# Layer-norm scaling moved from the vector engine to the scalar engine, with the edge-setup DMAs, pad fill and order check re-placed around it

A Trainium2 kernel in raw Bass, reviewed for correctness before it was run.

## The reference

~~~python
import numpy as np
import jax
import jax.numpy as jnp
def _softmax(x, axis=-1):
    return jax.nn.softmax(x, axis=axis)
def _gelu(x):
    return jax.nn.gelu(x, approximate=True)
def _silu(x):
    return jax.nn.silu(x)
def _sigmoid(x):
    return jax.nn.sigmoid(x)
def _layernorm(x, axis=-1, eps=1e-05):
    m = jnp.mean(x, axis=axis, keepdims=True)
    v = jnp.var(x, axis=axis, keepdims=True)
    return (x - m) / jnp.sqrt(v + eps)
def _scatter_add(tgt, idx, src, axis=0):
    return tgt.at[idx].add(src)
def _segment_sum(src, seg, n):
    return jax.ops.segment_sum(src, seg, n)
kernel_name = 'mk_gps_d1_gnn_r8_4bd44c'
def setup_inputs(seed: int=0):
    np.random.seed(seed)
    _w = jnp.asarray
    def _rec_inputs():
        import jax
        import jax.numpy as jnp
        _gk = jax.random.key(seed)
        x = -0.0003713 + 1 * jax.random.normal(jax.random.fold_in(_gk, 1), (6250, 256), jnp.float32)
        _s = jax.random.randint(jax.random.fold_in(_gk, 2), (100000,), 0, 6250, jnp.int32)
        _d = jax.random.randint(jax.random.fold_in(_gk, 3), (100000,), 0, 6250, jnp.int32)
        _loop = jnp.arange(6250, dtype=jnp.int32)
        src = jnp.concatenate([_s, _d, _loop])
        dst = jnp.concatenate([_d, _s, _loop])
        _o = jnp.argsort(dst, stable=True)
        src = src[_o]
        dst = dst[_o]
        edge_type_16 = jax.random.randint(jax.random.fold_in(_gk, 12), (206250,), 0, 16, jnp.int32)
        return (x, src, dst, edge_type_16)
    x, src, dst, edge_type_16 = _rec_inputs()
    def _L0_gnn_setup():
        import jax, jax.numpy as jnp
        import numpy as np
        NUM_NODES = 6250
        NUM_RELATIONS = 16
        HIDDEN_DIM = 256
        NUM_EDGES = 100000
        key = jax.random.key(seed)
        k_x, k_ei, k_et, k_wr, k_ws, k_b = jax.random.split(key, 6)
        x = jax.random.normal(k_x, (NUM_NODES, HIDDEN_DIM), dtype=jnp.float32)
        edge_index = jax.random.randint(k_ei, (2, NUM_EDGES), 0, NUM_NODES, dtype=jnp.int64)
        edge_type = jax.random.randint(k_et, (NUM_EDGES,), 0, NUM_RELATIONS, dtype=jnp.int64)
        lim = float(np.sqrt(6.0 / (HIDDEN_DIM + HIDDEN_DIM)))
        W_rel = jax.random.uniform(k_wr, (NUM_RELATIONS, HIDDEN_DIM, HIDDEN_DIM), minval=-lim, maxval=lim, dtype=jnp.float32)
        W_self = jax.random.uniform(k_ws, (HIDDEN_DIM, HIDDEN_DIM), minval=-lim, maxval=lim, dtype=jnp.float32)
        bias = jnp.zeros((HIDDEN_DIM,), dtype=jnp.float32)
        return {'x': x, 'edge_index': edge_index, 'edge_type': edge_type, 'W_rel': W_rel, 'W_self': W_self, 'bias': bias}
    _L0_gnn_all = _L0_gnn_setup()
    _L0_gnn_in = {k: v for k, v in _L0_gnn_all.items() if k in ('W_rel', 'W_self', 'bias')}
    del _L0_gnn_all
    def _L0_mix_setup():
        import math
        import jax, jax.numpy as jnp
        import numpy as np
        EPS_DIV = 1e-07
        EPS_NORM = 1e-12
        def _l2_normalize(x, axis):
            n = jnp.sqrt(jnp.sum(x * x, axis=axis, keepdims=True))
            return x / jnp.maximum(n, EPS_NORM)
        key = jax.random.key(seed)
        ks = jax.random.split(key, 5)
        b, N, C = (8, 512, 256)
        x = jax.random.normal(ks[0], (b, N, C), dtype=jnp.float32)
        W_qkv = jax.random.normal(ks[1], (C, 3 * C), dtype=jnp.float32) * (1.0 / math.sqrt(C))
        b_qkv = jax.random.normal(ks[2], (3 * C,), dtype=jnp.float32) * 0.02
        W_out = jax.random.normal(ks[3], (C, C), dtype=jnp.float32) * (1.0 / math.sqrt(C))
        b_out = jax.random.normal(ks[4], (C,), dtype=jnp.float32) * 0.02
        return {'x': x, 'W_qkv': W_qkv, 'b_qkv': b_qkv, 'W_out': W_out, 'b_out': b_out}
    _L0_mix_all = _L0_mix_setup()
    _L0_mix_in = {k: v for k, v in _L0_mix_all.items() if k in ('W_qkv', 'b_qkv', 'W_out', 'b_out')}
    del _L0_mix_all
    def _L0_ffn_setup():
        import jax, jax.numpy as jnp
        import numpy as np
        B, A = (512, 8)
        IN, OUT = (256, 256)
        SH1, SH2 = (256, 128)
        EH1, EH2 = (128, 64)
        E, TOPK = (4, 2)
        def _shared_mlp(x, W1, b1, W2, b2, W3, b3):
            h = jax.nn.relu(x @ W1 + b1)
            h = jax.nn.relu(h @ W2 + b2)
            return h @ W3 + b3
        def _experts_mlp(x, eW1, eb1, eW2, eb2, eW3, eb3):
            h = jax.nn.relu(jnp.einsum('baf,efh->ebah', x, eW1) + eb1[:, None, None, :])
            h = jax.nn.relu(jnp.einsum('ebah,ehg->ebag', h, eW2) + eb2[:, None, None, :])
            o = jnp.einsum('ebag,ego->ebao', h, eW3) + eb3[:, None, None, :]
            return jnp.moveaxis(o, 0, -1)
        key = jax.random.key(seed)
        ks = jax.random.split(key, 16)
        s = 0.05
        return {'x': jax.random.normal(ks[0], (B, A, IN), jnp.float32), 'sW1': jax.random.normal(ks[1], (IN, SH1), jnp.float32) * s, 'sb1': jnp.zeros((SH1,), jnp.float32), 'sW2': jax.random.normal(ks[2], (SH1, SH2), jnp.float32) * s, 'sb2': jnp.zeros((SH2,), jnp.float32), 'sW3': jax.random.normal(ks[3], (SH2, OUT), jnp.float32) * s, 'sb3': jnp.zeros((OUT,), jnp.float32), 'eW1': jax.random.normal(ks[4], (E, IN, EH1), jnp.float32) * s, 'eb1': jnp.zeros((E, EH1), jnp.float32), 'eW2': jax.random.normal(ks[5], (E, EH1, EH2), jnp.float32) * s, 'eb2': jnp.zeros((E, EH2), jnp.float32), 'eW3': jax.random.normal(ks[6], (E, EH2, OUT), jnp.float32) * s, 'eb3': jnp.zeros((E, OUT), jnp.float32), 'gW': jax.random.normal(ks[7], (IN, E), jnp.float32) * s, 'gb': jnp.zeros((E,), jnp.float32)}
    _L0_ffn_all = _L0_ffn_setup()
    _L0_ffn_in = {k: v for k, v in _L0_ffn_all.items() if k in ('sW1', 'sb1', 'sW2', 'sb2', 'sW3', 'sb3', 'eW1', 'eb1', 'eW2', 'eb2', 'eW3', 'eb3', 'gW', 'gb')}
    del _L0_ffn_all
    return {'x': x, 'src': src, 'dst': dst, 'edge_type_16': edge_type_16, 'L0_gnn_W_rel': _L0_gnn_in['W_rel'], 'L0_gnn_W_self': _L0_gnn_in['W_self'], 'L0_gnn_bias': _L0_gnn_in['bias'], 'L0_mix_W_qkv': _L0_mix_in['W_qkv'], 'L0_mix_b_qkv': _L0_mix_in['b_qkv'], 'L0_mix_W_out': _L0_mix_in['W_out'], 'L0_mix_b_out': _L0_mix_in['b_out'], 'L0_ffn_sW1': _L0_ffn_in['sW1'], 'L0_ffn_sb1': _L0_ffn_in['sb1'], 'L0_ffn_sW2': _L0_ffn_in['sW2'], 'L0_ffn_sb2': _L0_ffn_in['sb2'], 'L0_ffn_sW3': _L0_ffn_in['sW3'], 'L0_ffn_sb3': _L0_ffn_in['sb3'], 'L0_ffn_eW1': _L0_ffn_in['eW1'], 'L0_ffn_eb1': _L0_ffn_in['eb1'], 'L0_ffn_eW2': _L0_ffn_in['eW2'], 'L0_ffn_eb2': _L0_ffn_in['eb2'], 'L0_ffn_eW3': _L0_ffn_in['eW3'], 'L0_ffn_eb3': _L0_ffn_in['eb3'], 'L0_ffn_gW': _L0_ffn_in['gW'], 'L0_ffn_gb': _L0_ffn_in['gb']}
def reference(x, src, dst, edge_type_16, L0_gnn_W_rel, L0_gnn_W_self, L0_gnn_bias, L0_mix_W_qkv, L0_mix_b_qkv, L0_mix_W_out, L0_mix_b_out, L0_ffn_sW1, L0_ffn_sb1, L0_ffn_sW2, L0_ffn_sb2, L0_ffn_sW3, L0_ffn_sb3, L0_ffn_eW1, L0_ffn_eb1, L0_ffn_eW2, L0_ffn_eb2, L0_ffn_eW3, L0_ffn_eb3, L0_ffn_gW, L0_ffn_gb):
    import jax
    import jax.numpy as jnp
    def _L0_gnn_ref(x, edge_index, edge_type, W_rel, W_self, bias):
        import jax, jax.numpy as jnp
        import numpy as np
        NUM_NODES = 6250
        NUM_RELATIONS = 16
        HIDDEN_DIM = 256
        NUM_EDGES = 100000
        xw = jnp.einsum('nd,rdh->nrh', x, W_rel)
        src = edge_index[0]
        dst = edge_index[1]
        messages = xw[src, edge_type]
        agg = jax.ops.segment_sum(messages, dst, num_segments=NUM_NODES)
        out = agg + x @ W_self + bias
        return jax.nn.relu(out)
    def _L0_mix_ref(x, W_qkv, b_qkv, W_out, b_out):
        import math
        import jax, jax.numpy as jnp
        import numpy as np
        EPS_DIV = 1e-07
        EPS_NORM = 1e-12
        def _l2_normalize(x, axis):
            n = jnp.sqrt(jnp.sum(x * x, axis=axis, keepdims=True))
            return x / jnp.maximum(n, EPS_NORM)
        b, N, C = x.shape
        qkv = x @ W_qkv + b_qkv
        q, k, v = jnp.split(qkv, 3, axis=2)
        q = q - jnp.mean(q, axis=2, keepdims=True)
        k = k - jnp.mean(k, axis=2, keepdims=True)
        q2 = q * q
        k2 = k * k
        q2s = jnp.sum(q2, axis=2, keepdims=True)
        k2s = jnp.sum(k2, axis=2, keepdims=True)
        k2 = _l2_normalize(k2 / (k2s + EPS_DIV), axis=-2)
        q2 = _l2_normalize(q2 / (q2s + EPS_DIV), axis=-1)
        kv = jnp.einsum('bnc,bnd->bcd', k2, v)
        t2 = jnp.einsum('bnc,bcd->bnd', q2, kv) / math.sqrt(N)
        attn = v + t2
        return attn @ W_out + b_out
    def _L0_ffn_ref(x, sW1, sb1, sW2, sb2, sW3, sb3, eW1, eb1, eW2, eb2, eW3, eb3, gW, gb):
        import jax, jax.numpy as jnp
        import numpy as np
        B, A = (512, 8)
        IN, OUT = (256, 256)
        SH1, SH2 = (256, 128)
        EH1, EH2 = (128, 64)
        E, TOPK = (4, 2)
        def _shared_mlp(x, W1, b1, W2, b2, W3, b3):
            h = jax.nn.relu(x @ W1 + b1)
            h = jax.nn.relu(h @ W2 + b2)
            return h @ W3 + b3
        def _experts_mlp(x, eW1, eb1, eW2, eb2, eW3, eb3):
            h = jax.nn.relu(jnp.einsum('baf,efh->ebah', x, eW1) + eb1[:, None, None, :])
            h = jax.nn.relu(jnp.einsum('ebah,ehg->ebag', h, eW2) + eb2[:, None, None, :])
            o = jnp.einsum('ebag,ego->ebao', h, eW3) + eb3[:, None, None, :]
            return jnp.moveaxis(o, 0, -1)
        all_out = _experts_mlp(x, eW1, eb1, eW2, eb2, eW3, eb3)
        shared = _shared_mlp(x, sW1, sb1, sW2, sb2, sW3, sb3)
        gates = jax.nn.softmax(x @ gW + gb, axis=-1)
        topv, topi = jax.lax.top_k(gates, TOPK)
        topw = jax.nn.softmax(topv, axis=-1)
        sel = jnp.take_along_axis(all_out, topi[:, :, None, :], axis=-1)
        gated = jnp.sum(sel * topw[:, :, None, :], axis=-1)
        return shared + gated
    edge_index = jnp.stack([src, dst])
    xn = _layernorm(x, axis=-1)
    x = x + _L0_gnn_ref(xn, edge_index, edge_type_16, L0_gnn_W_rel, L0_gnn_W_self, L0_gnn_bias) + _L0_mix_ref(xn[None], L0_mix_W_qkv, L0_mix_b_qkv, L0_mix_W_out, L0_mix_b_out)[0]
    x = x + _L0_ffn_ref(_layernorm(x, axis=-1)[None], L0_ffn_sW1, L0_ffn_sb1, L0_ffn_sW2, L0_ffn_sb2, L0_ffn_sW3, L0_ffn_sb3, L0_ffn_eW1, L0_ffn_eb1, L0_ffn_eW2, L0_ffn_eb2, L0_ffn_eW3, L0_ffn_eb3, L0_ffn_gW, L0_ffn_gb)[0]
    return x
_drawn_inputs = setup_inputs
def setup_inputs(seed=0):
    import zlib
    import numpy as np
    out = dict(_drawn_inputs(seed))
    spreads = {'L0_gnn_bias': (0.0, 0.491),
     'L0_ffn_sb1': (0.0, 2.0),
     'L0_ffn_sb2': (0.0, 0.8),
     'L0_ffn_sb3': (0.0, 0.367),
     'L0_ffn_eb1': (0.0, 0.8),
     'L0_ffn_eb2': (0.0, 0.8),
     'L0_ffn_eb3': (0.0, 0.516),
     'L0_ffn_gb': (0.0, 0.8)}
    factors = {'L0_mix_b_out': 8.0,
     'L0_ffn_eW1': 5.64,
     'L0_ffn_eW2': 4.906,
     'L0_ffn_eW3': 3.939,
     'L0_ffn_gW': 3.75,
     'L0_ffn_sW1': 3.101}
    for name, (base, spread) in spreads.items():
        noise = np.random.default_rng([zlib.crc32(name.encode()), seed]).standard_normal(out[name].shape)
        drawn = base * np.exp(spread * noise) if base else spread * noise
        out[name] = jnp.asarray(drawn.astype(out[name].dtype))
    for name, factor in factors.items():
        out[name] = (out[name] * factor).astype(out[name].dtype)
    return out
~~~

## The kernel before

This version passed the check below.

Parts that the change does not touch are left out, as marked.

~~~python
from contextlib import ExitStack
from math import ceil, floor, sqrt
import numpy as np
import concourse.bass as bass
from concourse import mybir
from concourse.alu_op_type import AluOpType as ALU
F32 = mybir.dt.float32
F16 = mybir.dt.float16
I32 = mybir.dt.int32
ACT = mybir.ActivationFunctionType
AX = mybir.AxisListType
P = 128
D = 256
H = D // P
R = 16
N = 6250
E = 206250
T = -(-N // P)
TAIL = N - (T - 1) * P
NP = T * P
GN = 128
GT = P // GN
NG = T * GT
PAIRS = GN * R
DEG = E / N
FWD, BWD = 18, 17
BLOCKS = FWD + BWD
CAP = BLOCKS * P
HALF = FWD * P
HALVES = 2 * T
MASKED = HALF - 5 * P
FAR = 2.0 ** 20
TB = GT * BLOCKS
BANK_N = 32
ROWS, ROW = 110, E // 110
FETCH = E // 75
EPAD = E + CAP
PADDST = 8191
PAD_EDGES = ceil((NP - N) * DEG)
SCALE = 64.0
EPS_LN, EPS_DIV, EPS_NORM = 1e-5, 1e-7, 1e-12
Z = 4.3
CH = 7
XBUFS = TBUFS = 4
NEB = -(-E // P)
RH = R // 4
REL_LOADS = H * R // RH
MS = 3
L1 = 1 + -(-(T - 1) // MS)
PS = 3
J2 = (T - L1) // 2
EX, EH1, EH2 = 4, 128, 64
BIAS = 4 * D + EX
POST_C = 16 + P * H + 1 + P
RB = 5
OH = 12
U_AT = 3
AHEAD = 8
MSLOT = TB // MS
PSLOT = 2 * TB // PS
PE_AT = ((0, 1, 3, 10, 12, 17), (0, 9, 10, 16, 18, 21), (0, 9, 10, 16, 18, 21))
ACT_AT = ((1, 2, 5, 5, 7, 8, 13), (2, 9, 11, 12, 13, 14, 19), (2, 9, 11, 12, 13, 14, 19))
DVE_AT = ((0, 2, 4, 6, 8, 10, 14, 18), (1, 4, 10, 11, 14, 16, 20, 22), (1, 4, 10, 11, 14, 16, 20, 22))
# ... lines 64 to 70 left out
GP_FWD, GP_BWD = 0, FWD + 1
GP_HALF = GN // 8
# ... lines 73 to 82 left out
WIN = windows()
W16_ACT_AT = (12, 14)
WMAX = max(hi - lo for lo, hi in WIN) * R
QUARTERS = GN // BANK_N
IN_QUARTER = [[b for b, (lo, hi) in enumerate(WIN) if lo < (q + 1) * BANK_N and hi > q * BANK_N]
              for q in range(QUARTERS)]
FIRST = [bs[0] for bs in IN_QUARTER]
LAST = [bs[-1] for bs in IN_QUARTER]
assert FIRST[2] > LAST[0] + 1 and FIRST[3] > LAST[1] + 1 and FIRST[0] == 0 and LAST[3] == TB - 1
def build(nc, x, src, dst, etype, w_rel, w_self, g_bias, w_qkv, b_qkv, w_out, b_out, s_w1, s_b1,
# ... lines 93 to 95 left out
    with ctx:
        def sb(name, shape, dt=F32):
            return ctx.enter_context(nc.sbuf_tensor(name, shape, dt))
        def sem(name):
            return ctx.enter_context(nc.semaphore(name))
        table = nc.dram_tensor("table", (NP, 2 * D), F16).ap()
        sums_t = nc.dram_tensor("sums_t", (2 * NG * PAIRS, 2 * D), F16).ap()
        sums_d = nc.dram_tensor("sums_d", (NG * PAIRS, D), F32).ap()
        xnt_d = nc.dram_tensor("xnt_d", (T, P, 2 * D), F16).ap()
        q2nt_d = nc.dram_tensor("q2nt_d", (T, P, D), F32).ap()
        u_d = nc.dram_tensor("u_d", (T, P, D), F32).ap()
        src_p = nc.dram_tensor("src_p", (EPAD,), I32).ap()
        dst_p = nc.dram_tensor("dst_p", (EPAD,), I32).ap()
        typ_p = nc.dram_tensor("typ_p", (EPAD,), I32).ap()
# ... lines 110 to 162 left out
        def chunk(flat, width):
            return flat.rearrange("p (a b) -> p a b", b=width)
        xc = [chunk(ring_f[:, j * CH * D:(j + 1) * CH * D], D) for j in range(XBUFS)]
        ring_h = ring[:, :, :].rearrange("p a b -> p (a b)")
        s_h, s_h2 = (own[:, :, :, :].rearrange("p a b c -> p (a b c)") for own in (s_hi, s_lo))
        work_h = work[:, 12:12 + CH, :].rearrange("p a b -> p (a b)").bitcast(F16)
        tabc = [chunk(own, 2 * D) for own in (ring_h[:, 2 * XBUFS * CH * D:2 * (XBUFS + 1) * CH * D],
                                              s_h[:, 0:2 * CH * D], s_h2[:, 0:2 * CH * D], work_h)]
        work_f = work[:, :, :].rearrange("p a b -> p (a b)")
        rows = work_f[0:ROWS, 0:ROW].bitcast(I32)
        steps = hot[:, :, :].rearrange("p a b -> p (a b)")[0:ROWS, 0:ROW]
        assert ROW <= 12 * D and (XBUFS + 1) * CH <= TB
        wr_f = wr[:, :, :, :, :].rearrange("p a b c d -> p (a b c d)").bitcast(F32)
        src_w, dst_w, typ_w, srcf_w = (wr_f[0:HALVES, j * FETCH:(j + 1) * FETCH] for j in range(4))
        src_g, dst_g, typ_g = (own[:, 0:HALF].bitcast(I32) for own in (src_w, dst_w, typ_w))
        key_g, srcf_g = typ_w[:, 0:HALF], srcf_w[:, 0:HALF]
        places = wr_f[:, 4 * FETCH:4 * FETCH + HALF - MASKED]
        wstage = (work[:, 12:12 + RH, :], work[:, 12 + RH:12 + 2 * RH, :])
        st = sb("st", [P, CH, 6])
        mv = sb("mv", [P, 2, CH, 2])
        rstd = sb("rstd", [P, 2, CH])
        heads = sb("heads", [P, 1], I32)
        ec = sb("ec", [P, 8])
        ei = sb("ei", [P, 2], I32)
        rfb = sb("rfb", [ROWS, HALVES])
        half_c = sb("half_c", [P, 8])
        win = sb("win", [P, 4, FWD])
        bad = sb("bad", [P, 4])
        wvt_s = work[:, 2:4, :]
        wo_s = work[:, 4:6, :]
        wq_s = work[:, 6:12, :].rearrange("p (h c) d -> p h (c d)", h=H)
        bv_col = sb("bv_col", [P, H])
        bvb = sb("bvb", [P, H, P])
        bvo_b = sb("bvo_b", [P, D])
        pcol = sb("pcol", [P, 8])
        carrier = sb("carrier", [P, 1])
        flag = sb("flag", [1, 1], I32)
        flag_f = sb("flag_f", [1, 1])
        gp_i = sb("gp_i", [P, 5], I32)
        gp_f = sb("gp_f", [P, 3])
        gp_rows = ring[:, 0, :]
        gp_was, gp_new = ring_f[:, D:2 * D], ring_f[:, 2 * D:3 * D]
        gp_same = ring[:, 3, 0:P]
        gp_earlier = ring_f[:, 4 * D:4 * D + P]
        gp_keys = ring_f[:, 4 * D + P:5 * D]
        gp_parts = ring[:, 6:8, :]
        gp_left = ring_f[:, 8 * D:9 * D]
        banks = [ctx.enter_context(nc.psum_tensor(f"bank{i}", [P, 512], F32)) for i in range(8)]
        GB = banks[4]
        B5, B6, B7 = banks[5:8]
        names = """search_in consts_in x_in0 x_in1 x_in2 x_in3 weights_in mixing_in bias_in rel_in0 rel_in1 pad_made edges_pad
            rows_in next_in tail_in order_done ln_done sd_ready xn_ready hi_ready lo_ready tab_out0 tab_out1 tab_out2 tab_out3 rf_ready rf_wide
            row_ready row_got start_ready spans_ready places_made edges_got edges_kf srcf_ready turned turned_k turned_s prep_dve
            prep_act rel_lo mixw_pe idx_ready keys_ready hot_ready blocks_used hi_done lo_done w_done xg_in
            u_half u_ready u_out bias_parts batches bad_ready flag_sum flag_ready gp_clear gp_in0 gp_in1 gp_in2
            gp_key gp_wide gp_made gp_got gp_sum gp_new gp_out gp_row_in gp_row_made gp_row_out gp_done dve_g
            m_qtc m_q_out m_qt m_q2 m_q4 m_nb m_q2n m_sum m_in m_turned m_xnt m_xnt_out m_k m_k2 m_k2n m_k4
            m_used m_xn m_xh w16_ready w16_hi w16_lo mix_dve mix_act mix_pe p_in p_sd p_mix p_x1 p_ln p_xn2 p_xt
            p_xtc p_log p_h1s p_h1e p_h1 p_max p_exp p_gmax p_exp2 p_w5 p_wt p_wtc p_wb p_l2 p_h2 p_h2g p_l3
            p_out out_done dve_c dve_c2 dve_p dve_m""".split()
        s = {n: sem(n) for n in names}
        x_in, tab_out, rel_in = ([s[f"{n}{buf}"] for buf in range(k)]
                                 for n, k in (("x_in", XBUFS), ("tab_out", TBUFS), ("rel_in", 2)))
        got = [sem(f"got{i}") for i in range(TB // RB)]
        block = ctx.enter_context(nc.Block())
        def chunk_rows(c):
            return slice(c * CH * P, (c + 1) * CH * P)
        def turned_part(k):
            return [(o, (4 * k, min(4, n - 4 * k))) for o, n in enumerate((FWD, BWD))]
        NC_P = T // CH
        STORES = [len(range(buf, NC_P, TBUFS)) for buf in range(TBUFS)]
        LAST_P, LAST_J = divmod(N - (NC_P - 1) * CH * P, CH)
        SPRAY = LAST_P // 16 * 16
        LAST_X = (NC_P - 1) % XBUFS
        assert HALF <= FETCH and ROW <= FETCH and E % FETCH == 0 and E - BWD * P + PAD_EDGES > E - FETCH
        assert NC_P == 7 and T % CH == 0 and 96 <= SPRAY < LAST_P < P and LAST_J
        ENDING = BWD * P - PAD_EDGES
        @block.sync
        def _(sp):
            sp.dma_start(ident[:, :], c_ident).then_inc(s["search_in"], 16)
            sp.dma_start(group_c[:, :], c_group).then_inc(s["search_in"], 16)
            sp.dma_start(rows, dst.rearrange("(r c) -> r c", c=ROW)).then_inc(s["rows_in"], 16)
            def ln_in(c):
                own, first = xc[c % XBUFS], c * CH * P
                if c < NC_P - 1:
                    sp.dma_start(own, x[first:first + CH * P, :].rearrange("(p j) d -> p j d", j=CH))\
                      .then_inc(x_in[c % XBUFS], 16)
                    return
                sp.wait_ge(s["pad_made"], 1)
                for p0, p1 in ((0, SPRAY), (SPRAY, LAST_P)):
                    sp.dma_start(own[p0:p1, :, :], x[first + p0 * CH:first + p1 * CH, :]
                                 .rearrange("(p j) d -> p j d", j=CH)).then_inc(x_in[c % XBUFS], 16)
                sp.dma_start(own[LAST_P:LAST_P + 1, 0:LAST_J, :],
                             x[first + LAST_P * CH:N, :].rearrange("(p j) d -> p j d", p=1))\
                  .then_inc(x_in[c % XBUFS], 16)
            def ln_out(c):
                sp.wait_ge(s["lo_ready"], c + 1)
                if c + XBUFS < NC_P:
                    ln_in(c + XBUFS)
                sp.dma_start(table[c * CH * P:(c + 1) * CH * P, :].rearrange("(p j) d -> p j d", j=CH),
                             tabc[c % TBUFS]).then_inc(tab_out[c % TBUFS], 16)
            ln_in(0)
            ln_in(1)
            with nc.allow_non_contiguous_dma(reason="the first edge of each row"):
                sp.dma_start(heads[0:ROWS - 1, :], dst.rearrange("(r c) -> r c", c=ROW)[1:ROWS, 0:1])\
                  .then_inc(s["next_in"], 16)
            for k, (own, full) in enumerate(((dst_g, dst), (src_g, src), (typ_g, etype))):
                sp.dma_start(own[HALVES - 1:HALVES, 0:ENDING], full[E - ENDING:E].rearrange("(a c) -> a c", a=1))\
                  .then_inc(s["tail_in"], 16)
                sp.dma_start(own[HALVES - 1:HALVES, ENDING:HALF], c_pad[k:k + 1, 0:HALF - ENDING])\
                  .then_inc(s["tail_in"], 16)
            ln_in(2)
            ln_in(3)
            for c in range(NC_P):
                ln_out(c)
            sp.dma_start(post_c[:, :], c_post).then_inc(s["consts_in"], 16)
            def rel_load(k):
                h, r0 = k * RH // R, k * RH % R
                if k >= 2:
                    sp.wait_ge(s["rel_lo"], k - 1)
                sp.dma_start(wstage[k % 2], w_rel[r0:r0 + RH, h * P:(h + 1) * P, :].rearrange("r p c -> p r c"))\
                  .then_inc(rel_in[k % 2], 16)
            sp.wait_ge(s["order_done"], 1)
            sp.dma_start(wq_s, w_qkv.rearrange("(h p) c -> p h c", p=P)).then_inc(s["mixing_in"], 16)
            sp.dma_start(wo_s, w_out.rearrange("(h p) c -> p h c", p=P)).then_inc(s["mixing_in"], 16)
# ... lines 288 to 403 left out
        def _(pool):
# ... lines 405 to 407 left out
            pool.memset(idx_t[:, NG:NG + GT, :], 0)
            pool.memset(bad[:, :], 0.0).then_inc(s["idx_ready"], 1)
            pool.memset(gate[:, :], 1.0).then_inc(s["idx_ready"], 1)
            pool.memset(eps_ln[:, :], EPS_LN).then_inc(s["idx_ready"], 1)
            pool.iota(places, [[1, HALF - MASKED]], base=MASKED, channel_multiplier=0,
                      allow_small_or_imprecise_dtypes=True).then_inc(s["places_made"], 1)
            pool.iota(iota16[:, :], [[1, PAIRS]], base=0, channel_multiplier=0,
                      allow_small_or_imprecise_dtypes=True).then_inc(s["consts_in"], 1)
            def ln_pool(c):
                own = tabc[c % TBUFS]
                pool.wait_ge(s["hi_ready"], c + 1)
                pool.tensor_tensor(own[:, :, D:2 * D], xc[c % XBUFS], own[:, :, 0:D], ALU.subtract)\
                    .then_inc(s["lo_ready"], 1)
            pool.wait_ge(s["row_ready"], 1)
            pool.indirect_dma_start(srcf_g[:, 0:ROW].bitcast(I32), None,
                                    dst.rearrange("(r c) -> r c", c=ROW),
                                    bass.IndirectOffsetOnAxis(ap=ei[0:HALVES, 0:1], axis=0),
                                    bounds_check=ROWS - 1, oob_is_err=False).then_inc(s["row_got"], 16)
            ln_pool(0)
            pool.wait_ge(s["tail_in"], 6 * 16)
            pool.wait_ge(s["start_ready"], 1)
            for full, own in ((dst, dst_w), (src, src_w), (etype, typ_w)):
                pool.indirect_dma_start(own.bitcast(I32), None, full.rearrange("(r c) -> r c", c=FETCH),
                                        bass.IndirectOffsetOnAxis(ap=ei[0:HALVES, 1:2], axis=1),
                                        bounds_check=E - FETCH, oob_is_err=False).then_inc(s["edges_got"], 16)
            for c in range(1, NC_P):
                ln_pool(c)
            pool.wait_ge(s["turned_s"], 5)
            for buf in range(TBUFS):
                pool.wait_ge(tab_out[buf], STORES[buf] * 16)
            def indices(t, parity):
                pool.tensor_copy(idx_now[:, parity, :],
                                 idx_t[:, bass.ds(GT * t, GT), :].rearrange("p g b -> p (g b)"))\
                    .then_inc(s["idx_ready"], 1)
            def gather(t, parity, own):
                pool.wait_ge(s["idx_ready"], t + 7)
                for b in range(TB):
                    if b == FWD:
                        if not isinstance(t, int) or t:
                            for r in range(TB // RB):
# ... lines 448 to 456 left out
            def gather_all(own):
                indices(0, 0)
                gather(0, 0, own)
                with pool.Fori(0, T // 2) as k:
                    gather(2 * k + 1, 1, own)
                    gather(2 * k + 2, 0, own)
            pool.wait_ge(s["flag_ready"], 1)
            general = pool.value_load(flag[0:1, 0:1])
            with pool.If(general > 0):
                for k, (full, own) in enumerate(((dst_p, dst), (src_p, src), (typ_p, etype))):
                    pool.dma_start(full[0:E].rearrange("(r c) -> r c", c=ROW),
                                   own.rearrange("(r c) -> r c", c=ROW)).then_inc(s["edges_pad"], 16)
                    pool.dma_start(full[E:EPAD].rearrange("(r c) -> r c", c=P),
                                   c_pad[k, :].rearrange("(r c) -> r c", c=P)).then_inc(s["edges_pad"], 16)
                pool.wait_ge(s["edges_pad"], 96)
                with pool.Fori(0, NG * PAIRS // (2 * P)) as k:
# ... lines 473 to 475 left out
                with pool.Fori(0, NEB) as k:
# ... lines 477 to 493 left out
                    pool.sem_inc(s["batches"], 1)
                with pool.Fori(0, NG * PAIRS // P) as k:
                    pool.dma_start(gp_was, sums_d[bass.ds(k * P, P), :]).then_inc(s["gp_row_in"], 16)
                    pool.wait_ge(s["gp_row_made"], k + 1)
# ... lines 498 to 501 left out
                    pool.sem_inc(s["batches"], 1)
                for first, base in ((GP_FWD, 0), (GP_BWD, GN // 2)):
                    own = slice(first, first + GP_HALF)
                    pool.iota(idx_t[:, 0:NG, own].rearrange("p g (c a) -> p g c a", a=2),
                              [[2 * PAIRS, NG], [2 * P, GP_HALF // 2], [1, 2]], base=2 * R * base,
                              channel_multiplier=2)
                    pool.iota(key_t[:, 0:NG, own].rearrange("p g (c a) -> p g c a", a=2),
                              [[0, NG], [P, GP_HALF // 2], [0, 2]], base=R * base, channel_multiplier=1,
                              allow_small_or_imprecise_dtypes=True)
                    pool.memset(hot_v[:, first:first + GP_HALF:2], SCALE)
                pool.memset(idx_t[:, 0:NG, GP_FWD + GP_HALF:GP_BWD], 0)
                pool.memset(key_t[:, 0:NG, GP_FWD + GP_HALF:GP_BWD], -1.0)
                pool.drain().then_inc(s["gp_done"], 1)
                pool.wait_ge(s["gp_done"], 1)
                gather_all(sums_t)
            with pool.If(general < 1):
                gather_all(table)
        @block.scalar
        def _(act):
            act.wait_ge(s["idx_ready"], 6)
            act.activation(rstd[:, 0, 0:1], eps_ln[:, 0:1], ACT.Sqrt).then_inc(s["sd_ready"], 1)
            act.wait_ge(s["sd_ready"], 1)
            def ln_sd(c):
                act.wait_ge(s["ln_done"], c + 1)
                act.activation(rstd[:, c % 2, :], mv[:, c % 2, :, 1], ACT.Sqrt, bias=eps_ln[:, 0:1])\
                    .then_inc(s["sd_ready"], 1)
            def ln_hi(c):
                act.wait_ge(s["xn_ready"], c + 1)
                if c >= TBUFS:
                    act.wait_ge(tab_out[c % TBUFS], c // TBUFS * 16)
                act.activation(tabc[c % TBUFS][:, :, 0:D], xc[c % XBUFS], ACT.Copy).then_inc(s["hi_ready"], 1)
            ln_sd(0)
            ln_sd(1)
            ln_hi(0)
            for row, tile in ((b_qkv[D:2 * D], bias_row[0:1, 0:D]), (b_qkv[0:D], bias_row[0:1, D:2 * D]),
                              (b_out, bias_row[0:1, 2 * D:3 * D]), (g_bias, bias_row[0:1, 3 * D:4 * D]),
                              (g_b, bias_row[0:1, 4 * D:BIAS]), (s_b3, b3[EX:EX + 1, :])):
                act.dma_start(tile, row.rearrange("(a c) -> a c", a=1)).then_inc(s["bias_in"], 16)
            act.dma_start(b3[0:EX, :], e_b3).then_inc(s["bias_in"], 16)
            ln_sd(2)
            ln_hi(1)
            ln_sd(3)
            ln_hi(2)
            with nc.allow_non_contiguous_dma(reason="biases as columns"):
                for col, tile in ((s_b1.rearrange("(h p) -> p h", p=P), b1_col[:, 0:H]),
                                  (e_b1.rearrange("e p -> p e"), b1_col[:, H:H + EX]),
# ... lines 548 to 554 left out
            act.wait_ge(s["edges_got"], 48)
            act.activation(srcf_g, src_g, ACT.Copy).then_inc(s["srcf_ready"], 1)
            ln_hi(NC_P - 1)
            for k in range(5):
# ... lines 559 to 572 left out
            def hi_part(t, q):
# ... lines 574 to 577 left out
                for h in range(H):
                    act.activation(s_hi[:, h, :, n0:n0 + BANK_N],
                                   banks[2 * (q % 2) + h][:, :].rearrange("p (n r) -> p r n", r=R),
                                   ACT.Copy, scale=1.0 / SCALE).then_inc(s["hi_done"], 1)
            def m_act(m, step):
                later = not isinstance(m, int) or m > 0
                if step == "xt":
                    act.wait_ge(s["m_turned"], m + 1)
                    if later:
                        act.wait_ge(s["m_xnt_out"], m * 16)
                    act.activation(xnt_m[:, 0:D], B7[:, 0:D], ACT.Copy, scale=1.0 / SCALE).then_inc(s["m_xh"], 1)
                elif step == "sq":
                    act.wait_ge(s["m_k"], m + 1)
# ... lines 591 to 606 left out
            M_AT = {1: "xt", 3: "sq", 7: "k4", 10: "qt"}
# ... lines 608 to 627 left out
            def p_act(p, step):
# ... lines 629 to 635 left out
                elif step == "h1s":
                    act.wait_ge(s["p_h1s"], p + 1)
                    for j in range(H):
                        act.activation(h1[:, j, :], B6[:, j * P:(j + 1) * P], ACT.Relu,
                                       bias=b1_col[:, j:j + 1]).then_inc(s["p_h1"], 1)
                elif step == "h1e":
                    act.wait_ge(s["p_h1e"], p + 1)
                    for j in range(EX):
                        act.activation(h1[:, H + j, :], B5[:, j * P:(j + 1) * P], ACT.Relu,
                                       bias=b1_col[:, H + j:H + j + 1]).then_inc(s["p_h1"], 1)
                elif step == "exp":
                    act.wait_ge(s["p_max"], p + 1)
# ... lines 648 to 653 left out
                elif step == "h2":
                    act.wait_ge(s["p_l2"], p + 1)
                    act.activation(h2s, B6[:, 0:P], ACT.Relu, bias=b2_col[:, 0:1]).then_inc(s["p_h2"], 1)
                    for j in range(H):
                        act.activation(h2[:, j * P:(j + 1) * P], B6[:, (1 + j) * P:(2 + j) * P], ACT.Relu,
                                       bias=b2_col[:, 1 + j:2 + j]).then_inc(s["p_h2"], 1)
            STEPS = ["sd", "xt", "exp", "h1s", "exp2", "h1e", "h2"]
            def g_and_p(t, half, p0, at=ACT_AT):
# ... lines 662 to 676 left out
        def _(dve):
            chain = {"n": 0}
            def link(ins):
                chain["n"] += 1
                ins.then_inc(s["dve_c"], 1)
                dve.wait_ge(s["dve_c"], chain["n"])
            ln_links = {"n": 0}
            def ln_link(ins):
                ln_links["n"] += 1
                ins.then_inc(s["dve_p"], 1)
            def ln_stats(c):
                own = xc[c % XBUFS]
                dve.wait_ge(x_in[c % XBUFS], (c // XBUFS + (3 if c == NC_P - 1 else 1)) * 16)
                for j in range(CH):
                    ln_link(dve.bn_stats(st[:, j, :], own[:, j, :]))
                dve.wait_ge(s["dve_p"], ln_links["n"])
                dve.memset(carrier[:, :], 0.0)
                for j in range(CH):
                    ln_link(dve.bn_aggr(mv[:, c % 2, j, :], st[:, j, :]))
                dve.wait_ge(s["dve_p"], ln_links["n"])
                dve.nop().then_inc(s["ln_done"], 1)
            def ln_scale(c):
                own = xc[c % XBUFS]
                dve.wait_ge(s["sd_ready"], c + 2)
                ln_link(dve.reciprocal(rstd[:, c % 2, :], rstd[:, c % 2, :]))
                dve.wait_ge(s["dve_p"], ln_links["n"])
                for j in range(CH):
                    ins = dve.tensor_scalar(own[:, j, :], own[:, j, :], mv[:, c % 2, j, 0:1],
                                            rstd[:, c % 2, j:j + 1], ALU.subtract, ALU.mult)
                ins.then_inc(s["xn_ready"], 1)
            hv = slice(0, HALVES)
            first_col = group_c[hv, 2 * BLOCKS:2 * BLOCKS + 1]
            is_bwd, anchor, base_node, shift, span = (half_c[hv, j:j + 1] for j in range(5))
            dve.wait_ge(s["rows_in"], 16)
            dve.tensor_copy(rfb[:, :], rows[:, 0:1].to_broadcast([ROWS, HALVES])).then_inc(s["rf_ready"], 1)
            dve.wait_ge(s["search_in"], 32)
            dve.wait_ge(s["idx_ready"], 6)
            link(dve.tensor_scalar(is_bwd, first_col, float(T * GN), None, ALU.is_ge))
            link(dve.scalar_tensor_tensor(anchor, is_bwd, float(-(T - 1) * GN), first_col, ALU.mult, ALU.add))
            link(dve.scalar_tensor_tensor(base_node, is_bwd, float(-T * GN), first_col, ALU.mult, ALU.add))
            link(dve.tensor_scalar(shift, ident[hv, HALVES - 1:HALVES], float(PAD_EDGES), None, ALU.mult))
            link(dve.scalar_tensor_tensor(shift, is_bwd, float(-BWD * P), shift, ALU.mult, ALU.add))
            dve.wait_ge(s["rf_wide"], 1)
            link(dve.tensor_scalar(rfb[hv, hv], banks[0][hv, hv], anchor, None, ALU.is_lt, ALU.add,
                                   accum_out=ec[hv, 1:2]))
            link(dve.tensor_scalar(rfb[hv, 0:ROWS - HALVES], banks[0][hv, HALVES:ROWS], anchor, None, ALU.is_lt,
                                   ALU.add, accum_out=ec[hv, 2:3]))
            link(dve.tensor_tensor(ec[hv, 3:4], ec[hv, 1:2], ec[hv, 2:3], ALU.add))
            link(dve.tensor_scalar(ec[hv, 4:5], ec[hv, 3:4], -1.0, 0.0, ALU.add, ALU.max))
            dve.tensor_copy(ei[hv, 0:1], ec[hv, 4:5]).then_inc(s["row_ready"], 1)
            ln_stats(0)
            ln_stats(1)
            ln_scale(0)
            dve.wait_ge(s["row_got"], 16)
            row_f = srcf_g[:, 0:ROW]
            link(dve.tensor_copy(row_f, row_f.bitcast(I32)))
            link(dve.tensor_scalar(row_f, row_f, anchor, None, ALU.is_lt, ALU.add,
                                   accum_out=ec[hv, 5:6]))
            link(dve.scalar_tensor_tensor(ec[hv, 6:7], ec[hv, 4:5], float(ROW), ec[hv, 5:6], ALU.mult, ALU.add))
            dve.tensor_scalar(ei[hv, 1:2], ec[hv, 6:7], shift, 0.0, ALU.add, ALU.max)\
                .then_inc(s["start_ready"], 1)
            ln_stats(2)
            ln_scale(1)
            dve.wait_ge(s["next_in"], 16)
            link(dve.memset(steps[:, ROW - 1:ROW], 0.0))
            link(dve.tensor_tensor(steps[:, 0:ROW - 1], rows[:, 1:ROW], rows[:, 0:ROW - 1], ALU.subtract))
            link(dve.tensor_tensor(steps[0:ROWS - 1, ROW - 1:ROW], heads[0:ROWS - 1, :],
                                   rows[0:ROWS - 1, ROW - 1:ROW], ALU.subtract))
            link(dve.tensor_reduce(ec[0:ROWS, 0:1], steps, AX.X, ALU.min))
            dve.tensor_scalar(bad[0:ROWS, 0:1], ec[0:ROWS, 0:1], 0.0, None, ALU.is_lt).then_inc(s["order_done"], 1)
            ln_stats(3)
            ln_scale(2)
            fwd_lo, fwd_hi = group_c[hv, 0:FWD], group_c[hv, BLOCKS:BLOCKS + FWD]
            bwd_lo, bwd_hi = group_c[hv, FWD:BLOCKS], group_c[hv, BLOCKS + FWD:2 * BLOCKS]
            for j, (fwd, bwd, none) in enumerate(((fwd_lo, bwd_lo, -FAR), (fwd_hi, bwd_hi, FAR))):
                link(dve.tensor_tensor(win[hv, 2 + j, 0:BWD], bwd, fwd[:, 0:BWD], ALU.subtract))
                link(dve.scalar_tensor_tensor(win[hv, j, 0:BWD], win[hv, 2 + j, 0:BWD], is_bwd, fwd[:, 0:BWD],
                                              ALU.mult, ALU.add))
                link(dve.scalar_tensor_tensor(win[hv, j, BWD:FWD], is_bwd, none, fwd[:, BWD:FWD], ALU.mult, ALU.add))
            dve.wait_ge(s["lo_ready"], LAST_X + 1)
            dve.memset(xc[LAST_X][96:P, :, :], 0.0).then_inc(s["pad_made"], 1)
            ln_stats(4)
            ln_scale(3)
            link(dve.memset(half_c[hv, 4:5], FAR))
            dve.wait_ge(s["spans_ready"], 1)
            link(dve.tensor_tensor(half_c[0:T, 5:7], banks[7][0:T, 0:2], ec[0:T, 4:6], ALU.subtract))
            link(dve.scalar_tensor_tensor(half_c[0:T, 7:8], half_c[0:T, 5:6], float(ROW), half_c[0:T, 6:7], ALU.mult,
                                          ALU.add))
            link(dve.tensor_scalar(half_c[0:T, 7:8], half_c[0:T, 7:8], float(-BWD * P), None, ALU.add))
            link(dve.scalar_tensor_tensor(half_c[0:T, 4:5], ident[0:T, T - 1:T], float(PAD_EDGES), half_c[0:T, 7:8],
                                          ALU.mult, ALU.add))
            link(dve.tensor_scalar(bad[0:T, 2:3], half_c[0:T, 4:5], float(MASKED), None, ALU.is_lt))
            link(dve.tensor_scalar(bad[0:T, 3:4], half_c[0:T, 4:5], float(HALF), None, ALU.is_gt))
            dve.wait_ge(s["places_made"], 1)
            link(dve.tensor_scalar(places[hv, :], places[hv, :], span, FAR, ALU.is_ge, ALU.mult))
            ln_stats(5)
# ... lines 773 to 776 left out
            dve.wait_ge(s["edges_got"], 48)
            rel = dst_g.bitcast(F32)
            link(dve.tensor_scalar(rel, dst_g, base_node, None, ALU.subtract))
            link(dve.scalar_tensor_tensor(key_g, rel, float(R), typ_g, ALU.mult, ALU.add))
            dve.tensor_tensor(key_g[:, MASKED:HALF], key_g[:, MASKED:HALF], places[hv, :], ALU.add)\
                .then_inc(s["edges_kf"], 1)
            in_block = rel.rearrange("p (b c) -> p b c", c=P)
            link(dve.tensor_tensor(gate[hv, 0:FWD], in_block[:, :, P - 1], win[hv, 1, :], ALU.is_ge))
            link(dve.tensor_tensor(gate[hv, FWD:2 * FWD], in_block[:, :, 0], win[hv, 0, :], ALU.is_lt))
            dve.tensor_reduce(bad[hv, 1:2], gate[hv, 0:2 * FWD], AX.X, ALU.add).then_inc(s["bad_ready"], 1)
            dve.wait_ge(s["flag_sum"], 1)
            link(dve.tensor_reduce(flag_f[:, :], banks[2][0:1, 0:4], AX.X, ALU.add))
# ... lines 789 to 799 left out
            dve.wait_ge(s["prep_dve"], 2)
            dve.wait_ge(s["lo_ready"], NC_P)
            def weights_dve(step):
                if step < REL_LOADS:
                    h, r0 = step * RH // R, step * RH % R
                    dve.wait_ge(s["prep_act"], 2 * step + 2)
                    dve.scalar_tensor_tensor(wr[:, 1, h, r0:r0 + RH, :].rearrange("p r d -> p (r d)"),
                                             wstage[step % 2].rearrange("p r d -> p (r d)"), SCALE,
                                             wr[:, 0, h, r0:r0 + RH, :].rearrange("p r d -> p (r d)"),
                                             ALU.mult, ALU.subtract).then_inc(s["rel_lo"], 1)
                elif step < REL_LOADS + H:
                    h = step - REL_LOADS
# ... lines 812 to 841 left out
                else:
# ... lines 843 to 845 left out
                    dve.scalar_tensor_tensor(parts[:, 1, :, :].rearrange("p h c -> p (h c)"),
                                             own[:, :, :].rearrange("p h c -> p (h c)"), SCALE,
                                             parts[:, 0, :, :].rearrange("p h c -> p (h c)"),
                                             ALU.mult, ALU.subtract).then_inc(s["w16_lo"], 1)
            def keys(t, b0, b1, n):
                for g in range(b0 // BLOCKS, (b1 - 1) // BLOCKS + 1):
                    lo, hi = max(b0, g * BLOCKS), min(b1, (g + 1) * BLOCKS)
                    own = key_t[:, bass.ds(GT * t + g, 1), lo - g * BLOCKS:hi - g * BLOCKS]
                    ins = dve.tensor_copy(key_now[:, lo:hi], own.rearrange("p o b -> p (o b)"))
                ins.then_inc(s["keys_ready"], 1)
                dve.wait_ge(s["keys_ready"], n)
            def one_hot(t, b):
# ... lines 858 to 891 left out
            NM = 6
            def m_dve(m, step, k=0, mask=False):
                inside = post_c[:, 16 + P * H:17 + P * H] if mask else ones[:, 0:1]
                later = not isinstance(m, int) or m > 0
                def mlink(n, ins):
                    ins.then_inc(s["dve_m"], 1)
                    dve.wait_ge(s["dve_m"], m * NM + n)
                if step == "xn":
# ... lines 900 to 930 left out
            M_AT = {1: "xt", 2: "xn", 4: "k", 9: "sum"}
            WEIGHTS_AT = [0, 1, 2, 3, 4, 5, 6, 7, 8, 9, 11, 12, 14, 15, 16]
# ... lines 933 to 952 left out
            with dve.If(general > 0):
                with dve.Fori(0, NEB) as k:
                    NL = 6
                    def step(n, ins):
                        ins.then_inc(s["dve_g"], 1)
                        dve.wait_ge(s["dve_g"], k * NL + n)
                    for j in range(3):
# ... lines 960 to 977 left out
                with dve.Fori(0, NG * PAIRS // P) as k:
                    NR = 3
                    def step(n, ins):
                        ins.then_inc(s["dve_g"], 1)
                        dve.wait_ge(s["dve_g"], k * NR + (NEB * 6 + 1 + n))
                    dve.wait_ge(s["gp_row_in"], k * 16 + 16)
# ... lines 984 to 1023 left out
            NPC = 16
            pchain = {"n": 0}
            def plink(p, ins):
                pchain["n"] += 1
                ins.then_inc(s["dve_c2"], 1)
                dve.wait_ge(s["dve_c2"], p * NPC + pchain["n"])
            def p_dve(p, step):
# ... lines 1031 to 1091 left out
            STEPS = ["x1", "xn2", "max", "gate", "gate2", "wt", "h2g", "out"]
# ... lines 1093 to 1114 left out
        def _(pe):
            mm = nc.tensor.matmul
            pe.wait_ge(s["search_in"], 32)
            pe.wait_ge(s["rf_ready"], 1)
            mm(banks[0][0:HALVES, 0:ROWS], rfb[:, 0:HALVES], ident[0:ROWS, 0:ROWS], start=True, stop=True)\
                .then_inc(s["rf_wide"], 1)
            pe.wait_ge(s["start_ready"], 1)
            mm(banks[7][0:T, 0:2], ident[0:HALVES, T:HALVES], ec[0:HALVES, 4:6], start=True, stop=True)\
# ... lines 1123 to 1139 left out
            pe.wait_ge(s["turned_s"], 5)
            mm(banks[2][0:1, 0:4], ones[:, 0:1], bad[:, :], start=True, stop=True).then_inc(s["flag_sum"], 1)
            pe.wait_ge(s["flag_ready"], 1)
            pe.wait_ge(s["turned_k"], 5)
# ... lines 1144 to 1237 left out
            M_AT = {0: "xt", 2: "kq", 8: "sum", 10: "qt"}
# ... lines 1239 to 1337 left out
            STEPS = ["mix", "xt", "l1", "wt", "l2", "l3"]
# ... lines 1339 to 1356 left out
_INS = ["x", "src", "dst", "edge_type_16", "L0_gnn_W_rel", "L0_gnn_W_self", "L0_gnn_bias", "L0_mix_W_qkv",
# ... lines 1358 to 1360 left out
def consts():
    ident = np.eye(P, dtype=np.float32)
    iota = np.tile(np.arange(PAIRS, dtype=np.float16), (P, 1))
# ... lines 1364 to 1377 left out
def kernel(**inputs):
# ... lines 1379 to 1382 left out
    for name, a in [(n, inputs[n]) for n in _INS] + list(consts().items()):
        a = np.ascontiguousarray(a)
        arrays[name] = a
        args.append(nc.dram_tensor(name, a.shape, mybir.dt.from_np(a.dtype), kind="ExternalInput").ap())
    args.append(nc.dram_tensor("out", (N, D), F32, kind="ExternalOutput").ap())
# ... lines 1388 to 1391 left out
~~~

## The change

The change takes load off the vector engine during the layer-norm and edge-search prologue. The vector engine now produces only `rstd` and a bias `-mean * rstd` per row, and the scalar engine applies both with one Identity activation per row slot before it makes the fp16 high half. The edge-tail and row-head loads are issued from the scalar queue, the zero fill of the last chunk runs on GpSimd, and the sortedness check runs later. One integer-to-float copy is folded into the comparison that follows it.

~~~diff
--- before.py
+++ after.py
@@ -180,8 +180,9 @@
         wstage = (work[:, 12:12 + RH, :], work[:, 12 + RH:12 + 2 * RH, :])
         st = sb("st", [P, CH, 6])
         mv = sb("mv", [P, 2, CH, 2])
         rstd = sb("rstd", [P, 2, CH])
+        nbias = sb("nbias", [P, 2, CH])
         heads = sb("heads", [P, 1], I32)
         ec = sb("ec", [P, 8])
         ei = sb("ei", [P, 2], I32)
         rfb = sb("rfb", [ROWS, HALVES])
@@ -210,9 +211,9 @@
         banks = [ctx.enter_context(nc.psum_tensor(f"bank{i}", [P, 512], F32)) for i in range(8)]
         GB = banks[4]
         B5, B6, B7 = banks[5:8]
         names = """search_in consts_in x_in0 x_in1 x_in2 x_in3 weights_in mixing_in bias_in rel_in0 rel_in1 pad_made edges_pad
-            rows_in next_in tail_in order_done ln_done sd_ready xn_ready hi_ready lo_ready tab_out0 tab_out1 tab_out2 tab_out3 rf_ready rf_wide
+            rows_in next_in tail_in order_done ln_done ln_scaled sd_ready xn_ready hi_ready lo_ready tab_out0 tab_out1 tab_out2 tab_out3 rf_ready rf_wide
             row_ready row_got start_ready spans_ready places_made edges_got edges_kf srcf_ready turned turned_k turned_s prep_dve
             prep_act rel_lo mixw_pe idx_ready keys_ready hot_ready blocks_used hi_done lo_done w_done xg_in
             u_half u_ready u_out bias_parts batches bad_ready flag_sum flag_ready gp_clear gp_in0 gp_in1 gp_in2
             gp_key gp_wide gp_made gp_got gp_sum gp_new gp_out gp_row_in gp_row_made gp_row_out gp_done dve_g
@@ -262,16 +263,8 @@
                 sp.dma_start(table[c * CH * P:(c + 1) * CH * P, :].rearrange("(p j) d -> p j d", j=CH),
                              tabc[c % TBUFS]).then_inc(tab_out[c % TBUFS], 16)
             ln_in(0)
             ln_in(1)
-            with nc.allow_non_contiguous_dma(reason="the first edge of each row"):
-                sp.dma_start(heads[0:ROWS - 1, :], dst.rearrange("(r c) -> r c", c=ROW)[1:ROWS, 0:1])\
-                  .then_inc(s["next_in"], 16)
-            for k, (own, full) in enumerate(((dst_g, dst), (src_g, src), (typ_g, etype))):
-                sp.dma_start(own[HALVES - 1:HALVES, 0:ENDING], full[E - ENDING:E].rearrange("(a c) -> a c", a=1))\
-                  .then_inc(s["tail_in"], 16)
-                sp.dma_start(own[HALVES - 1:HALVES, ENDING:HALF], c_pad[k:k + 1, 0:HALF - ENDING])\
-                  .then_inc(s["tail_in"], 16)
             ln_in(2)
             ln_in(3)
             for c in range(NC_P):
                 ln_out(c)
@@ -431,8 +424,10 @@
                                         bass.IndirectOffsetOnAxis(ap=ei[0:HALVES, 1:2], axis=1),
                                         bounds_check=E - FETCH, oob_is_err=False).then_inc(s["edges_got"], 16)
             for c in range(1, NC_P):
                 ln_pool(c)
+                if c == LAST_X:
+                    pool.memset(xc[c][96:P, :, :], 0.0).then_inc(s["pad_made"], 1)
             pool.wait_ge(s["turned_s"], 5)
             for buf in range(TBUFS):
                 pool.wait_ge(tab_out[buf], STORES[buf] * 16)
             def indices(t, parity):
@@ -517,16 +512,30 @@
             with pool.If(general < 1):
                 gather_all(table)
         @block.scalar
         def _(act):
+            with nc.allow_non_contiguous_dma(reason="the first edge of each row"):
+                act.dma_start(heads[0:ROWS - 1, :], dst.rearrange("(r c) -> r c", c=ROW)[1:ROWS, 0:1])\
+                  .then_inc(s["next_in"], 16)
+            for k, (own, full) in enumerate(((dst_g, dst), (src_g, src), (typ_g, etype))):
+                act.dma_start(own[HALVES - 1:HALVES, 0:ENDING], full[E - ENDING:E].rearrange("(a c) -> a c", a=1))\
+                  .then_inc(s["tail_in"], 16)
+                act.dma_start(own[HALVES - 1:HALVES, ENDING:HALF], c_pad[k:k + 1, 0:HALF - ENDING])\
+                  .then_inc(s["tail_in"], 16)
             act.wait_ge(s["idx_ready"], 6)
             act.activation(rstd[:, 0, 0:1], eps_ln[:, 0:1], ACT.Sqrt).then_inc(s["sd_ready"], 1)
             act.wait_ge(s["sd_ready"], 1)
             def ln_sd(c):
                 act.wait_ge(s["ln_done"], c + 1)
                 act.activation(rstd[:, c % 2, :], mv[:, c % 2, :, 1], ACT.Sqrt, bias=eps_ln[:, 0:1])\
                     .then_inc(s["sd_ready"], 1)
             def ln_hi(c):
+                own = xc[c % XBUFS]
+                act.wait_ge(s["ln_scaled"], c + 1)
+                for j in range(CH):
+                    ins = act.activation(own[:, j, :], own[:, j, :], ACT.Identity, bias=nbias[:, c % 2, j:j + 1],
+                                         scale=rstd[:, c % 2, j:j + 1])
+                ins.then_inc(s["xn_ready"], 1)
                 act.wait_ge(s["xn_ready"], c + 1)
                 if c >= TBUFS:
                     act.wait_ge(tab_out[c % TBUFS], c // TBUFS * 16)
                 act.activation(tabc[c % TBUFS][:, :, 0:D], xc[c % XBUFS], ACT.Copy).then_inc(s["hi_ready"], 1)
@@ -695,16 +704,13 @@
                     ln_link(dve.bn_aggr(mv[:, c % 2, j, :], st[:, j, :]))
                 dve.wait_ge(s["dve_p"], ln_links["n"])
                 dve.nop().then_inc(s["ln_done"], 1)
             def ln_scale(c):
-                own = xc[c % XBUFS]
                 dve.wait_ge(s["sd_ready"], c + 2)
                 ln_link(dve.reciprocal(rstd[:, c % 2, :], rstd[:, c % 2, :]))
                 dve.wait_ge(s["dve_p"], ln_links["n"])
-                for j in range(CH):
-                    ins = dve.tensor_scalar(own[:, j, :], own[:, j, :], mv[:, c % 2, j, 0:1],
-                                            rstd[:, c % 2, j:j + 1], ALU.subtract, ALU.mult)
-                ins.then_inc(s["xn_ready"], 1)
+                dve.scalar_tensor_tensor(nbias[:, c % 2, :], mv[:, c % 2, :, 0], -1.0, rstd[:, c % 2, :], ALU.mult,
+                                         ALU.mult).then_inc(s["ln_scaled"], 1)
             hv = slice(0, HALVES)
             first_col = group_c[hv, 2 * BLOCKS:2 * BLOCKS + 1]
             is_bwd, anchor, base_node, shift, span = (half_c[hv, j:j + 1] for j in range(5))
             dve.wait_ge(s["rows_in"], 16)
@@ -728,23 +734,15 @@
             ln_stats(1)
             ln_scale(0)
             dve.wait_ge(s["row_got"], 16)
             row_f = srcf_g[:, 0:ROW]
-            link(dve.tensor_copy(row_f, row_f.bitcast(I32)))
-            link(dve.tensor_scalar(row_f, row_f, anchor, None, ALU.is_lt, ALU.add,
+            link(dve.tensor_scalar(row_f, row_f.bitcast(I32), anchor, None, ALU.is_lt, ALU.add,
                                    accum_out=ec[hv, 5:6]))
             link(dve.scalar_tensor_tensor(ec[hv, 6:7], ec[hv, 4:5], float(ROW), ec[hv, 5:6], ALU.mult, ALU.add))
             dve.tensor_scalar(ei[hv, 1:2], ec[hv, 6:7], shift, 0.0, ALU.add, ALU.max)\
                 .then_inc(s["start_ready"], 1)
             ln_stats(2)
             ln_scale(1)
-            dve.wait_ge(s["next_in"], 16)
-            link(dve.memset(steps[:, ROW - 1:ROW], 0.0))
-            link(dve.tensor_tensor(steps[:, 0:ROW - 1], rows[:, 1:ROW], rows[:, 0:ROW - 1], ALU.subtract))
-            link(dve.tensor_tensor(steps[0:ROWS - 1, ROW - 1:ROW], heads[0:ROWS - 1, :],
-                                   rows[0:ROWS - 1, ROW - 1:ROW], ALU.subtract))
-            link(dve.tensor_reduce(ec[0:ROWS, 0:1], steps, AX.X, ALU.min))
-            dve.tensor_scalar(bad[0:ROWS, 0:1], ec[0:ROWS, 0:1], 0.0, None, ALU.is_lt).then_inc(s["order_done"], 1)
             ln_stats(3)
             ln_scale(2)
             fwd_lo, fwd_hi = group_c[hv, 0:FWD], group_c[hv, BLOCKS:BLOCKS + FWD]
             bwd_lo, bwd_hi = group_c[hv, FWD:BLOCKS], group_c[hv, BLOCKS + FWD:2 * BLOCKS]
@@ -752,12 +750,17 @@
                 link(dve.tensor_tensor(win[hv, 2 + j, 0:BWD], bwd, fwd[:, 0:BWD], ALU.subtract))
                 link(dve.scalar_tensor_tensor(win[hv, j, 0:BWD], win[hv, 2 + j, 0:BWD], is_bwd, fwd[:, 0:BWD],
                                               ALU.mult, ALU.add))
                 link(dve.scalar_tensor_tensor(win[hv, j, BWD:FWD], is_bwd, none, fwd[:, BWD:FWD], ALU.mult, ALU.add))
-            dve.wait_ge(s["lo_ready"], LAST_X + 1)
-            dve.memset(xc[LAST_X][96:P, :, :], 0.0).then_inc(s["pad_made"], 1)
             ln_stats(4)
             ln_scale(3)
+            dve.wait_ge(s["next_in"], 16)
+            link(dve.memset(steps[:, ROW - 1:ROW], 0.0))
+            link(dve.tensor_tensor(steps[:, 0:ROW - 1], rows[:, 1:ROW], rows[:, 0:ROW - 1], ALU.subtract))
+            link(dve.tensor_tensor(steps[0:ROWS - 1, ROW - 1:ROW], heads[0:ROWS - 1, :],
+                                   rows[0:ROWS - 1, ROW - 1:ROW], ALU.subtract))
+            link(dve.tensor_reduce(ec[0:ROWS, 0:1], steps, AX.X, ALU.min))
+            dve.tensor_scalar(bad[0:ROWS, 0:1], ec[0:ROWS, 0:1], 0.0, None, ALU.is_lt).then_inc(s["order_done"], 1)
             link(dve.memset(half_c[hv, 4:5], FAR))
             dve.wait_ge(s["spans_ready"], 1)
             link(dve.tensor_tensor(half_c[0:T, 5:7], banks[7][0:T, 0:2], ec[0:T, 4:6], ALU.subtract))
             link(dve.scalar_tensor_tensor(half_c[0:T, 7:8], half_c[0:T, 5:6], float(ROW), half_c[0:T, 6:7], ALU.mult,
~~~

## The check

The check is the build for the chip, then a run in the instruction-level simulator with its race detector on. The run must end, and the outputs must be finite and agree with the reference within bounds. The ways it can end:

A. it passes
B. a data race: two accesses to the same memory (SBUF, PSUM or DRAM) that nothing orders, a PSUM bank conflict among them
C. a semaphore race: a wait that different increments can meet, or an increment or clear that is not ordered with a wait and can change what the wait sees
D. deadlock or hang: instructions wait on each other for ever, whether the build finds the cycle, the simulator stops, or the run times out
E. NaN or inf turns up in an output or on the way
F. wrong values: finite, but they differ from the reference by more than the check allows
G. a read of memory that was never written or still holds another tile's data, or an access out of bounds
H. the build refuses the kernel: no space, an operand or instruction that the hardware rules do not allow, or a check of the builder such as low-precision accumulation
I. the chip stops the program with an error

## The review, before the run

**`nbias` and `rstd`, two slots by chunk parity.** These carry the new hand-off and come first.
- The vector engine writes `nbias[:, c % 2, :]` and signals `ln_scaled`. The reciprocal before it is waited for through `dve_p`. The scalar engine waits `act.wait_ge(s["ln_scaled"], c + 1)`, so it sees both operands.
- Slot reuse: `ln_scale(c+2)` waits for `sd_ready` at c+4, which `ln_sd(c+2)` raises. In the visible order (`ln_sd(2)`, `ln_hi(1)`, `ln_sd(3)`, `ln_hi(2)`), `ln_sd(c+2)` follows `ln_hi(c)`.
- `ln_hi(c)` itself waits for `xn_ready` after its seven activations. Neither the new square root nor the new bias can therefore overtake the reads.
- The `ln_sd` calls for chunks 4 to 6 are in omitted lines. Safety there needs the same rhythm, with `ln_sd` at most two chunks ahead and after `ln_hi(c)`. The visible calls leave exactly one `ln_sd` of lead at that point.

**`mv`.** `ln_scale(c)` reads the mean on the vector engine, and `bn_aggr` rewrites that parity two chunks later on the same engine. The old `tensor_scalar` had the same order. The variance read is covered by the `sd_ready` wait.

**`xc` chunks.**
- Load to statistics is ordered by `x_in`, and statistics to the in-place activations by `ln_done`. That `nop` follows a `dve_p` wait.
- Only the last of the seven activations signals `xn_ready`. The old vector loop also signalled only on its last instruction, with a reader on another engine. The Trainium skill's TensorE page describes ScalarE and VectorE as strict FIFO.
- Reload goes through `hi_ready`, then `lo_ready`, then SP's `ln_in(c + XBUFS)`.

**Pad fill.**
- `LAST_X` is 6 % 4 = 2. GpSimd clears `xc[2][96:P]` straight after `ln_pool(2)`, and SP waits for `pad_made` before chunk 6 is loaded.
- ACT's reads and writes of that chunk are ordered by `hi_ready` >= 3.
- The one pair without a semaphore is GpSimd's own read in `ln_pool(2)` followed by its `memset`. This is a write after a read, in program order, on the same partitions. The Trainium skill's GPSIMD page warns about reading partitions that a different core wrote; here each core clears only partitions it has just read.
- This place deserves the least trust, since the old code had a `lo_ready` wait there.

**Counts.**
- `x_in[2]` reaches 16 + 3 × 16 = 64, and chunk 6 waits for (1 + 3) × 16 = 64.
- `tail_in` still gets 6 × 16, and `next_in` still gets 16.
- `ln_scaled` and `xn_ready` each rise once per chunk to 7. `pad_made` has one producer and one wait.

**Deadlock.**
- The scalar queue issues its DMAs before any wait, so GpSimd's `tail_in` wait depends on nothing later.
- `ln_stats(4)` needs `x_in[0]` = 32, which needs `lo_ready` = 1, which needs `ln_hi(0)`. That needs only `ln_scale(0)`.
- `ln_hi(2)` needs `ln_scale(2)`, which needs `ln_sd(2)`, already issued. GpSimd reaches the pad fill before `ln_pool(3)`, so SP's wait closes no cycle.

**Order check.** `rows` covers 1875 floats of `work`, below the `tabc[3]` region that starts at slot 12. SP still waits for `order_done` before it loads `wq_s` and `wo_s` over `rows`. `bad` column 0 is written before `bad_ready` in the same stream. Column 0 of `ec` does not meet PE's read of columns 4:6.

**Integer input.** `row_f.bitcast(I32)` now feeds `tensor_scalar` with an fp32 pointer scalar and an fp32 `accum_out`. The kernel already runs `tensor_scalar(rel, dst_g, base_node, ...)` in place from int32 to fp32. Values are below 2^24, so the comparison is exact. Only the pairing with `accum_out` is new, and the accumulator goes to an fp32 tile.

**Builder limits.** Identity with pointer bias and scale is an ordinary activation. `nbias` costs 56 bytes per partition. The semaphores number about 140 of the 256 on the core, of which some are reserved.

**Numerics.** `x * rstd - mean * rstd` has a mean near zero, so it differs from the old form by about 1e-7. Padding rows give exactly zero.

Chances: A 84%, B 7%, C 1%, D 2%, E 1%, F 2%, G 1%, H 2%, I 0%.

Forecast: A

## The result

The version failed with a data race.

~~~text
RaceCondition: Serialization hazard (Pool instruction with Q7 core 6 writing SBUF partitions 96-111 then Pool instruction with Q7 core 0 writing SBUF partitions 96-111): the earlier instruction is Pool instruction #21 and engine Pool is only synchronized with Pool instructions through #11 when the current instruction issues; two Q7 cores both reading, or both writing, the same 16 SBUF partitions at the same time can corrupt data and hang the Pool engine (seen on trn2 hardware). Make the Pool engine wait for the earlier instruction's completion before it issues the current one.
Earlier instruction:
I-465 :  PL TensorTensor wait:S[hi_ready]>=3 out=[dt.float16@s_lo_set+256:[[4096, 128], [512, 7], [1, 256]]] in=[dt.float32@ring_set+3584:[[8960, 128], [1, 1792]], dt.float16@s_lo_set:[[4096, 128], [512, 7], [1, 256]]] op=AluOpType.subtract  update:S[lo_ready]++1
Current instruction:
I-466 :  PL Memset out=[dt.float32@ring_set+863744:[[8960, 32], [1, 1792]]] mode=Const constant=0  update:S[pad_made]++1
~~~

## The repair

A later version passed the same check. Against the failing version:

~~~diff
--- before.py
+++ after.py
@@ -420,19 +420,21 @@
             pool.wait_ge(s["tail_in"], 6 * 16)
             pool.wait_ge(s["start_ready"], 1)
             for full, own in ((dst, dst_w), (src, src_w), (etype, typ_w)):
                 pool.indirect_dma_start(own.bitcast(I32), None, full.rearrange("(r c) -> r c", c=FETCH),
                                         bass.IndirectOffsetOnAxis(ap=ei[0:HALVES, 1:2], axis=1),
                                         bounds_check=E - FETCH, oob_is_err=False).then_inc(s["edges_got"], 16)
             for c in range(1, NC_P):
                 ln_pool(c)
                 if c == LAST_X:
+                    pool.wait_ge(s["lo_ready"], c + 1)
                     pool.memset(xc[c][96:P, :, :], 0.0).then_inc(s["pad_made"], 1)
+                    pool.wait_ge(s["pad_made"], 1)
             pool.wait_ge(s["turned_s"], 5)
             for buf in range(TBUFS):
                 pool.wait_ge(tab_out[buf], STORES[buf] * 16)
             def indices(t, parity):
                 pool.tensor_copy(idx_now[:, parity, :],
                                  idx_t[:, bass.ds(GT * t, GT), :].rearrange("p g b -> p (g b)"))\
                     .then_inc(s["idx_ready"], 1)
             def gather(t, parity, own):
                 pool.wait_ge(s["idx_ready"], t + 7)
~~~

## Why

The fault is the new pair of lines in GpSimd's loop, `if c == LAST_X:` and `pool.memset(xc[c][96:P, :, :], 0.0).then_inc(s["pad_made"], 1)`. They come straight after `ln_pool(c)`, with no wait between.

The message can be tied to these lines by counting. `ln_pool(c)` waits for `hi_ready` at `c + 1`, and the earlier instruction waits for `S[hi_ready]>=3`, so it is `ln_pool(2)`. `LAST_X` is 6 % 4 = 2, the trip on which the memset is issued. A ring row holds 8960 floats and `xc[2]` starts at 2 × 7 × 256 = 3584. Partition 96 of that chunk is therefore 96 × 8960 + 3584 = 863744, the offset printed for the memset.

The subtraction covers 128 partitions, and the tool gives partitions 96-111 of it to Q7 core 6. The memset covers 32 partitions starting at 96, and the tool gives its partitions 96-111 to core 0. So the two instructions do not use the same core for the same partitions. The message does not say how it maps cores. Counting cores from the instruction's first partition would give this result.

Program order does not help between two different cores. Core 0 may begin the memset once its own share of the subtraction is done, while core 6 is still working on partitions 96-111. The message says Pool was synchronised only through instruction #11 when the memset issued, and the subtraction is #21.

The reported overlap is of partitions, not bytes. The subtraction writes `s_lo_set` and the memset writes `ring_set`. The rule in the message forbids two cores writing the same 16 partitions at once.

There is also an overlap of bytes that the message does not name. The subtraction reads `xc[2]`, including the rows the memset clears. If core 0 ran ahead, the low half for those rows could be computed from zeros.

In the version before, the vector engine did the fill behind `dve.wait_ge(s["lo_ready"], LAST_X + 1)`. The change moved the fill to GpSimd and dropped that wait.

The repair adds `pool.wait_ge(s["lo_ready"], c + 1)` before the memset. In the printed code `lo_ready` rises once per `ln_pool`, so the value 3 needs the subtraction of chunk 2 to have completed. That ends both the reported write/write overlap and the unreported read/write one. It is a cure, because it waits for the earlier instruction's completion, as the message asks.

The second added line, `pool.wait_ge(s["pad_made"], 1)` after the memset, guards the other side. The next Pool instruction is `ln_pool(3)`, again over 128 partitions. Nothing in the printed code makes its `hi_ready` wait depend on the memset. By the same rule, core 6 could meet core 0 there. No run shows a version with only the first wait, so the need for the second line follows from the rule and is not run.

Nothing else differs between the failing and the passing version. The Identity activations, `nbias`, the DMAs moved to the scalar queue, the delayed order check and the folded integer conversion therefore have no part in the fault.

## On a chip

It could do harm on the chip. The tool message says that such an overlap can corrupt data and hang the Pool engine and was seen on trn2 hardware, and the Trainium skill's "GPSIMD Engine Reference" says that consecutive Pool instructions are no barrier between the Q7 cores. No chip run of this kernel is shown, so how often it would strike is open.

## The review in hindsight

The review stopped at the right pair and called it the place that "deserves the least trust", but closed it with "here each core clears only partitions it has just read". That took the map from core k to partitions 16k to 16k+15 as fixed for every instruction. The GPSIMD page's general statement supports that map, and the page calls its extended-addressing table irrelevant to ordinary elementwise ops, so on the page alone the step was reasonable. The tool message shows that the check maps an instruction starting at partition 96 differently.

The review treated the pair as a write after a read of the same bytes. It did not ask whether two cores write the same partitions.

The code gave two warnings before any run. The slice `xc[c][96:P, :, :]` starts at partition 96, while the subtraction before it covers all 128. The diff deletes the completion wait on `lo_ready` in front of the fill. The review noted that deletion and accepted program order in its place.

The other neighbour, the memset followed by `ln_pool(3)`, was not examined for a race.

The counts, the deadlock argument and the hand-off of `nbias` agree with the later run, which passed with those lines unchanged.

## What to carry to other kernels

When work moves onto GpSimd, do not let program order stand in for a semaphore between two Pool instructions that touch the same partitions. Compare their start partitions: an instruction starting at partition 96 was checked as running on core 0 there, while a 128-partition instruction uses core 6. Where the starts differ, wait for completion before the odd instruction and again after it, even if the bytes written are disjoint. Equal starts alone do not show that a pair is safe. A completion wait that a move deletes has to be replaced on the new engine or shown to be unneeded there.
